# A change to a kernel

A Trainium2 kernel in raw Bass. Each change is traced through the code before it is run; then its result is given, and at the end why.

## The inputs

From the reference program:

~~~python
kernel_name = 'mk_flamingo_gated_d1_seqx_r2_e673a0'
~~~

The reference program's inputs, by name, type and shape:

~~~text
x: float32 [2, 2048, 512]
ctx_1024: float32 [2, 128, 512]
mask_BxS2_bk0: bool [2, 128]
g_xattn: float32 [1]
g_ffn: float32 [1]
L0_xattn_rms_scale: float32 [512]
L0_xattn_q_w: float32 [4, 512, 128]
L0_xattn_kv_w: float32 [2, 1, 512, 128]
L0_xattn_out_w: float32 [4, 128, 512]
L0_ffn_w_gate: float32 [1536, 512]
L0_ffn_w_up: float32 [1536, 512]
L0_ffn_w_down: float32 [512, 1536]
~~~

## The kernel

This version passes the check below. Parts that the changes do not touch are left out, as marked.

~~~python
import concourse.bass as bass
from concourse import mybir
from contextlib import ExitStack
P = 128
BATCH, SEQ, D = 2, 2048, 512
CTX, NH, HD = 128, 4, 128
FF = 1536
BLOCK = 32
KD = D // P
OT = FF // P
TILES = BATCH * SEQ // P
CHUNK = 512
TPC = CHUNK // P
CHUNKS = TILES // TPC
PAIR = 2 * CHUNK
UPC = OT // 2
UNITS = CHUNKS * UPC
# ... lines 18 to 21 left out
LEAD = 8
KB = 1024
def at(n):
    return n + 1 + LEAD
def flamingo_kernel(nc, x, ctx_in, mask, g_xattn, g_ffn, rms_scale, q_w, kv_w, out_w, w_gate, w_up, w_down,
# ... lines 27 to 29 left out
    ALU, ACT, AX = mybir.AluOpType, mybir.ActivationFunctionType, mybir.AxisListType
    SIZE = {F32: 4, F16: 2, I16: 2, U16: 2, I32: 4, U8: 1}
    h_dram = nc.dram_tensor("h_scratch", (CHUNKS, P, TPC, D), F32, kind="Internal").ap()
    g_dram = nc.dram_tensor("gate_scratch", (UNITS, P, PAIR), F32, kind="Internal").ap()
    u_dram = nc.dram_tensor("up_scratch", (UNITS, P, PAIR), F32, kind="Internal").ap()
    wg_dram = nc.dram_tensor("w_gate_parts", (OT, P, 2, KD, P), F16, kind="Internal").ap()
    wu_dram = nc.dram_tensor("w_up_parts", (OT, P, 2, KD, P), F16, kind="Internal").ap()
    wd_dram = nc.dram_tensor("w_down_parts", (3, KD, P, 2, KD, P), F16, kind="Internal").ap()
    es = ExitStack()
    with es:
        arena = es.enter_context(nc.sbuf_tensor("arena", [P, 207 * KB // 4], F32))
# ... lines 41 to 43 left out
        def view(at_byte, shape, dt):
            n = SIZE[dt]
            for s in shape:
                n *= s
            assert at_byte % 4 == 0 and n % 4 == 0 and at_byte + n <= 207 * KB, (at_byte, shape)
            v = arena[:, at_byte // 4:(at_byte + n) // 4]
            if dt != F32:
                v = v.bitcast(dt)
            if len(shape) > 1:
                names = "abcde"[:len(shape)]
                v = v.rearrange(f"p ({' '.join(names)}) -> p {' '.join(names)}",
                                **{c: s for c, s in zip(names[1:], shape[1:])})
            return v
        H = view(0, [TILES, D], F32)
        class Small:
            top = 204 * KB
            end = 207 * KB
        def small(shape, dt=F32):
            n = SIZE[dt]
            for s in shape:
                n *= s
            if n % 4:
                v = view(Small.top, [2], dt)[:, 0:1]
                n = 4
            else:
                v = view(Small.top, shape, dt)
            Small.top += n
            assert Small.top <= Small.end
            return v
        ident = small([P])
        ident16 = small([P], F16)
        gates = small([2])
        w_row, w_all = small([3]), small([3])
        w_pow, w_scale, w_undo = small([3]), small([3]), small([3])
        x_row, x_all = small([1]), small([1])
        g_row, g_all = small([2]), small([2])
        gg_row, gg_all = small([1]), small([1])
        u_row, u_all = small([1]), small([1])
        p_row, p_all = small([1]), small([1])
        s_x, s_g, s_gg, s_u, s_p = (small([1]) for _ in range(5))
        i_x, i_g, i_gg, i_u, i_p = (small([1]) for _ in range(5))
# ... lines 85 to 91 stand in the diff
        p_acc, p_peak = small([2]), small([UNITS])
        WRAW = view(144 * KB, [OT, D], F32)
        W_HI = view(88 * KB, [2, 3, D], F16)
        W_QI = view(94 * KB, [2, 3, D], I16)
        W_LO = view(94 * KB, [2, 3, D], F16)
        W_T = view(100 * KB, [4, 2, KD, P], F16)
        V_RAW = view(184 * KB, [3, D], F32)
        V_QI = view(190 * KB, [3, D], I16)
        V_LO = view(190 * KB, [3, D], F16)
        V_HI = view(193 * KB, [3, D], F16)
        V_T = view(196 * KB, [3, 2, KD, P], F16)
        M_RAW = view(152 * KB, [2, 2, D], F32)
        M_SUM = view(194 * KB, [2, M_GROUPS * 2], F32)
        STATS = 64 * KB
        BN_X = view(STATS, [TILES, 6], F32)
        BN_H = view(STATS + 768, [TILES, 6], F32)
        st = [view(STATS + 1536 + 128 * i, [TILES], F32) for i in range(20)]
        mean_x, var_x, r_x, ra, rb, rc, rd, hmax, hmin, mean_h, var_h, r_h, c_h, nmr_x = st[:14]
        bn_c = view(STATS + 1536 + 2560, [BATCH, 6], F32)
        W_BMAX, W_RECIP, W_BSCALE = (view(STATS + 4672 + 768 * i, [OT, D // BLOCK], F32) for i in range(3))
        RK = view(STATS + 6976, [2, HD // 2], F32)
        QC = view(72 * KB, [2, NH, CHUNK], F32)
        QS = view(88 * KB, [2, NH, CHUNK], F32)
# ... lines 115 to 117 left out
        XTC = view(136 * KB, [2, 2, KD, CHUNK], F16)
# ... lines 119 to 129 left out
        TAB = view(186 * KB, [2, 2, CHUNK], F32)
        CX = view(194 * KB, [BATCH, D], F32)
        CXT = view(198 * KB, [KD, CTX], F32)
        VT = view(200 * KB, [BATCH, CTX], F32)
        KN = view(201 * KB, [BATCH, CTX], F32)
        KR = view(202 * KB, [BATCH, HD], F32)
        KR2 = view(198 * KB, [BATCH, HD], F32)
        KM = view(199 * KB, [2, BATCH, HD // 2], F32)
        MB = view(203 * KB, [BATCH, CTX], F32)
        a0 = STATS + 1536 + 2560 + 64
        MU8 = view(a0, [BATCH, CTX], U8)
        RMS = view(a0 + 256, [KD], F32)
        st_c = [view(a0 + 288 + 8 * i, [BATCH], F32) for i in range(6)]
        NMX = view(a0 + 352, [2, NH], F32)
        RSUM = view(a0 + 384, [2, NH], F32)
        RINV = view(a0 + 416, [2, NH], F32)
        v_row, v_all = view(a0 + 448, [2], F32), view(a0 + 456, [2], F32)
        v_pow, v_scale, v_undo = (view(a0 + 464 + 8 * i, [2], F32) for i in range(3))
        v_sum = view(a0 + 500, [BATCH], F32)
        q_undo, o_gate = view(a0 + 488, [1], F32), view(a0 + 492, [1], F32)
        XT = view(72 * KB, [CHUNKS, 2, KD, CHUNK], F16)
        G = view(0, [UNITS, PAIR], I16)
        W = view(136 * KB, [OT, 2, KD, P], F16)
        STG = view(160 * KB, [3, 2, CHUNK], F32)
        XI = view(172 * KB, [TPC, D], I16)
        XH = view(176 * KB, [TPC, D], F16)
        XL = view(180 * KB, [TPC, D], F16)
        GB = view(172 * KB, [6, PAIR], F32)
        SQ = view(196 * KB, [2, PAIR], U16)
        GQ = view(200 * KB, [2, PAIR], I16)
        LU = view(96 * KB, [UPC, PAIR], F32)
        UR = view(172 * KB, [6, PAIR], F32)
        U0 = view(132 * KB, [UPC, PAIR], I16)
        UA = view(196 * KB, [3, PAIR], I16)
        AB = view(120 * KB, [3, PAIR], I16)
        OH = view(96 * KB, [2, OT, CHUNK], F16)
        OL = view(120 * KB, [2, OT, CHUNK], F16)
        WD = view(144 * KB, [3, KD, 2, KD, P], F16)
        UB = view(168 * KB, [3, PAIR], F32)
        HB = view(180 * KB, [2, TPC, D], F32)
        UI = view(196 * KB, [2, PAIR], I16)
        OI = view(200 * KB, [2, PAIR], I16)
        def col(v, n):
            return v[:, bass.ds(n, 1)]
# ... lines 174 to 195 left out
        asteps = sem("scalar_steps")
        psteps = sem("tensor_steps")
        gsteps = sem("gpsimd_steps")
        peaks = sem("peaks_over_partitions")
        counted = {}
        def event(name):
            counted[name] = sem(name)
            return counted[name]
        wq_ready, ws_ready, whi_ready, wlo_ready, wtrans, wt_ready = (event(n) for n in (
            "wq_ready", "ws_ready", "whi_ready", "wlo_ready", "w_transposed", "wt_ready"))
        w_summed, wb_ready = event("w_summed"), event("wb_ready")
        xn_ready, xn_trans, xtc_hi, xtc_lo, q_ready, roped = (event(n) for n in (
            "xn_ready", "xn_transposed", "xtc_hi", "xtc_lo", "q_ready", "roped"))
        scores_ready, masked, max_ready, exp_ready, inv_ready, probs_ready = (event(n) for n in (
            "scores_ready", "masked", "max_ready", "exp_ready", "inv_ready", "probs_ready"))
        probs_trans, pt_hi, pt_lo, attn_ready, h_ready, h_stats = (event(n) for n in (
# ... lines 212 to 218 stand in the diff
        ua_ready, pab_ready, pab2_ready, p_peaked, p_folded = (event(n) for n in (
            "ua_ready", "pab_ready", "pab2_ready", "p_peaked", "p_folded"))
        ui_ready, oi_ready, oh_ready, ol_ready, down_ready, y_ready = (event(n) for n in (
            "ui_ready", "oi_ready", "oh_ready", "ol_ready", "down_ready", "y_ready"))
        block = es.enter_context(nc.Block())
        marks = {}
        up_src = w_up.rearrange("(g s p) d -> g p s d", p=P, s=3)
        down_src = w_down.rearrange("(j p) (s d) -> j p s d", p=P, d=D)
        flat_src = [w_up.rearrange("(p q) d -> p (q d)", p=P), w_down.rearrange("(p q) f -> p (q f)", p=P)]
        x_src = x.rearrange("b (c t p) d -> (b c) p t d", p=P, t=TPC)
        out_dst = out.rearrange("b (c t p) d -> (b c) p t d", p=P, t=TPC)
        def ahead(j, i, d):
            if isinstance(j, int) and 8 * j + i + d >= TILES:
                return None
            e, tt = divmod(i + d, TPC)
            return j * 2 + e, e % 2, tt, (j + e // 2) // 2
        @block.vector
        def _(dve):
            for name, s in counted.items():
                if name in DVE_EVENTS:
                    dve.sem_inc(s, LEAD)
            n_steps = [0]
            def step(ins, mark=None):
# ... lines 242 to 244 left out
                if mark:
                    marks[mark] = n_steps[0]
            def rsqrt(y, a, root, t, mark, act_step):
                marks[mark] = n_steps[0]
# ... lines 249 to 305 left out
            for g in range(4):
                dve.wait_ge(ld_w[g], 16)
                step(nc.vector.tensor_reduce(
                    W_BMAX[:, 3 * g:3 * g + 3, :].rearrange("p t b -> p (t b)"),
                    by_block(WRAW[:, 3 * g:3 * g + 3]), axis=AX.X, op=ALU.max, apply_absolute_value=True))
            step(nc.vector.tensor_reduce(w_row[:, 0:1], W_BMAX, axis=AX.XY, op=ALU.max), "w_row")
# ... lines 312 to 337 left out
            power_scale(w_all[:, 0:1], w_pow[:, 0:1], w_scale[:, 0:1], w_undo[:, 0:1])
# ... lines 339 to 344 left out
            step(nc.vector.tensor_reduce(v_row[:, 1:2], v_sum, axis=AX.X, op=ALU.max), "vw_row")
# ... lines 346 to 378 left out
            def mask_and_max(c, tt, b):
# ... lines 380 to 386 left out
                nc.vector.tensor_reduce(NMX[:, s, :], SC[:, s], axis=AX.X, op=ALU.max,
                                        negate=True).then_inc(max_ready, 1)
            def normalise(c, tt):
# ... lines 390 to 393 left out
                nc.vector.tensor_tensor(EX[:, s], EX[:, s], RINV[:, s, :].unsqueeze(2).broadcast_to([P, NH, CTX]),
                                        ALU.mult).then_inc(probs_ready, 1)
# ... lines 396 to 410 left out
            def residual(c, tt):
                m = c * TPC + tt
                dve.wait_ge(attn_ready, at(m))
                nc.vector.scalar_tensor_tensor(H[:, m, :], banks[OB][:, :], o_gate, H[:, m, :],
                                               ALU.mult, ALU.add).then_inc(h_ready, 1)
            def statistics(c, tt):
                m = c * TPC + tt
                dve.wait_ge(h_ready, at(m))
                nc.vector.bn_stats(BN_H[:, m, :], H[:, m, :])
                nc.vector.tensor_reduce(col(hmax, m), H[:, m, :], axis=AX.X, op=ALU.max)
                nc.vector.tensor_reduce(col(hmin, m), H[:, m, :], axis=AX.X, op=ALU.min).then_inc(h_stats, 1)
            def slot(j, i):
                c, par, tt, b = ahead(j, i, 0)
                nxt, row, head = ahead(j, i, 1), ahead(j, i, ROW_AHEAD), ahead(j, i, HEAD_AHEAD)
# ... lines 425 to 436 left out
                if row:
                    xt_low(*row[:3])
# ... lines 439 to 447 left out
            for i in range(4):
                dve.wait_ge(st_w[i], 16 * OT // 4)
# ... lines 450 to 460 left out
            with dve.Fori(0, CHUNKS // 2 - 2) as j:
                for i in range(2 * TPC):
                    slot(j, i)
            for j in (CHUNKS // 2 - 2, CHUNKS // 2 - 1):
                for i in range(2 * TPC):
                    slot(j, i)
                    if (j, i) == (CHUNKS // 2 - 1, 0):
                        dve.wait_ge(peaks, PK["w_up_down"])
                        power_scale(w_all[:, 1:3], w_pow[:, 1:3], w_scale[:, 1:3], w_undo[:, 1:3])
                if j == CHUNKS // 2 - 2:
                    dve.wait_ge(w_summed, at(4 * M_GROUPS - 1))
                    for m in range(2):
                        step(nc.vector.tensor_reduce(w_row[:, m + 1:m + 2], M_SUM[:, m], axis=AX.X, op=ALU.max),
                             "w_rows")
            statistics(CHUNKS - 1, TPC - 1)
            dve.wait_ge(h_stats, at(TILES - 1))
            moments(BN_H, mean_h, var_h, ra, rb)
            step(nc.vector.tensor_scalar(ra, var_h, 1e-5, None, ALU.add))
            rsqrt(r_h, ra, rb, rd, "var_h", AS["root_var_h"])
            step(nc.vector.tensor_tensor(ra, hmax, mean_h, ALU.subtract))
            step(nc.vector.tensor_tensor(rb, mean_h, hmin, ALU.subtract))
            step(nc.vector.tensor_tensor(ra, ra, rb, ALU.max))
            step(nc.vector.tensor_tensor(ra, ra, r_h, ALU.mult))
            step(nc.vector.tensor_reduce(x_row, ra, axis=AX.X, op=ALU.max), "x_row")
            dve.wait_ge(peaks, PK["x"])
            scale_of(s_x, i_x, x_all, QMAX)
            step(nc.vector.tensor_scalar(c_h, r_h, i_x, None, ALU.mult))
            def quantise_row(n, s):
                dve.wait_ge(x_trans, at(n - TPC))
                nc.vector.tensor_scalar(XI[:, s, :], H[:, n, :], col(mean_h, n), col(c_h, n),
                                        ALU.subtract, ALU.mult).then_inc(xi_ready, 1)
                dve.wait_ge(xi_ready, at(n))
# ... lines 493 to 505 stand in the diff
                quantise_row(TPC + tt, tt)
            step(nc.vector.tensor_scalar(d_g, w_undo[:, 0:1], s_x, None, ALU.mult))
            step(nc.vector.tensor_scalar(d_u, w_undo[:, 1:2], s_x, None, ALU.mult))
            step(nc.vector.memset(gg_run, 0.0))
            step(nc.vector.memset(p_acc, 0.0))
            def block_scales(c, m):
                dve.wait_ge(ld_v, (c + 1) * 16)
                bmax, recip, scale = W_BMAX[:, 0:3], W_RECIP[:, 0:3], W_BSCALE[:, 0:3]
                nc.vector.tensor_reduce(bmax.rearrange("p t b -> p (t b)"), by_block(V_RAW), axis=AX.X, op=ALU.max,
                                        apply_absolute_value=True).then_inc(wb_ready, 1)
                dve.wait_ge(wb_ready, at(c * 4))
                nc.vector.tensor_scalar(scale, bmax, 1.0 / QMAX4, TINY, ALU.mult, ALU.max).then_inc(wb_ready, 1)
                dve.wait_ge(wb_ready, at(c * 4 + 1))
                nc.vector.reciprocal(recip, scale).then_inc(wb_ready, 1)
                dve.wait_ge(wb_ready, at(c * 4 + 2))
                nc.vector.tensor_scalar(scale, scale, w_scale[:, m:m + 1], None, ALU.mult).then_inc(wb_ready, 1)
                dve.wait_ge(wb_ready, at(c * 4 + 3))
# ... lines 523 to 529 stand in the diff
                    if k == 3:
                        weights_low(c + 4, V_RAW, V_LO, V_HI)
                    if rows and k >= 2:
                        quantise_row((c + 2) * TPC + k - 2, k - 2)
            with dve.Fori(0, 4) as c:
                gate_chunk(c, 1, True)
            with dve.Fori(4, CHUNKS - 2) as c:
                gate_chunk(c, 2, True)
            for c in (CHUNKS - 2, CHUNKS - 1):
                gate_chunk(c, 2, False)
            dve.wait_ge(stg_peaked, at(UNITS - 1))
            step(nc.vector.tensor_reduce(g_row[:, 0:1], g_peak, axis=AX.X, op=ALU.max))
            step(nc.vector.tensor_reduce(g_row[:, 1:2], g_top, axis=AX.X, op=ALU.max), "g_row")
            dve.wait_ge(peaks, PK["gate"])
            step(nc.vector.tensor_scalar(tmp1[:, 0:1], g_all[:, 0:1], d_g, None, ALU.mult))
            scale_of(s_g, i_g, tmp1[:, 0:1], QMAX)
            step(nc.vector.tensor_scalar(c_g, i_g, d_g, None, ALU.mult), "c_g")
            dve.wait_ge(asteps, AS["top_sig"])
            step(nc.vector.tensor_scalar(top_sq, top_sig, 65536.0, 65535.0, ALU.mult, ALU.min))
            step(nc.vector.tensor_tensor(top_g, top_i, top_sq, ALU.mult))
            with dve.Fori(0, CHUNKS // 2) as c:
                for k in range(2 * UPC):
                    q = c * (2 * UPC) + k
                    dve.wait_ge(sig_ready, at(q))
                    nc.vector.tensor_scalar(SQ[:, k % 2, :], GB[:, k % 6, :], 65536.0, 65535.0, ALU.mult,
                                            ALU.min).then_inc(sq_ready, 1)
# ... lines 556 to 568 stand in the diff
            step(nc.vector.tensor_reduce(gg_row, gg_run, axis=AX.X, op=ALU.max))
            step(nc.vector.tensor_tensor(gg_row, gg_row, top_g, ALU.max), "gg_row")
            dve.wait_ge(peaks, PK["product"])
            step(nc.vector.tensor_scalar(tmp1[:, 1:2], s_g, 1.0 / 65536.0, None, ALU.mult))
            step(nc.vector.tensor_scalar(tmp1[:, 2:3], gg_all, tmp1[:, 1:2], None, ALU.mult))
            scale_of(s_gg, i_gg, tmp1[:, 2:3], QMAX)
            step(nc.vector.tensor_scalar(c_gg, i_gg, tmp1[:, 1:2], None, ALU.mult))
            def second_half(c, late=False):
                for k in range(2 * UPC):
                    q = c * (2 * UPC) + k
# ... lines 579 to 594 stand in the diff
            scale_of(s_u, i_u, tmp1[:, 0:1], QMAX)
            step(nc.vector.tensor_scalar(c_u, i_u, d_u, None, ALU.mult), "c_u")
            dve.wait_ge(gg_ready, at(UNITS - 1))
            def product_peaks(i, unused):
                for k in range(UPC):
                    n = i * UPC + k
                    q = peak_chunk(i) * UPC + k
                    s = k % 3
                    dve.wait_ge(p_peaked, at(n - 1))
                    if k in DVE_ABS:
                        nc.vector.scalar_tensor_tensor(AB[:, s, :], G[:, q, :], -1.0, G[:, q, :], ALU.mult,
                                                       ALU.max).then_inc(pab2_ready, 1)
                        dve.wait_ge(pab2_ready, at(i * len(DVE_ABS) + DVE_ABS.index(k)))
                    else:
                        dve.wait_ge(pab_ready, at(i * len(ACT_ABS) + ACT_ABS.index(k)))
                    dve.wait_ge(ua_ready, at(n))
                    nc.vector.tensor_copy(col(p_peak, n), p_acc[:, 1 - k % 2:2 - k % 2]).then_inc(p_folded, 1)
                    nc.vector.tensor_tensor_reduce(unused[:, k], AB[:, s, :], UA[:, s, :], 1.0, 0.0, op0=ALU.mult,
                                                   op1=ALU.max, accum_out=p_acc[:, k % 2:k % 2 + 1]) \
                        .then_inc(p_peaked, 1)
            product_peaks(0, LU)
            with dve.Fori(1, CHUNKS - 1) as i:
                product_peaks(i, UR)
            product_peaks(CHUNKS - 1, LU)
            step(nc.vector.tensor_tensor(tmp1[:, 0:1], s_gg, s_u, ALU.mult))
            dve.wait_ge(p_peaked, at(UNITS - 1))
            dve.wait_ge(p_folded, at(UNITS - 1))
            step(nc.vector.tensor_reduce(p_row, p_peak, axis=AX.X, op=ALU.max))
            step(nc.vector.tensor_tensor(p_row, p_row, p_acc[:, 1:2], ALU.max), "p_row")
            dve.wait_ge(peaks, PK["output"])
            step(nc.vector.tensor_scalar(tmp1[:, 1:2], p_all, tmp1[:, 0:1], None, ALU.mult))
            scale_of(s_p, i_p, tmp1[:, 1:2], QMAX)
            step(nc.vector.tensor_scalar(c_p, tmp1[:, 0:1], i_p, None, ALU.mult))
            def product_units(c, par, ups=None):
                for k in range(UPC):
                    q, s = c * UPC + k, k % 2
                    up = UI[:, s, :] if ups is None else ups[:, k]
                    dve.wait_ge(ui_ready, at(q))
                    nc.vector.scalar_tensor_tensor(OI[:, s, :], G[:, q, :], c_p, up, ALU.mult,
# ... lines 634 to 653 left out
            with dve.Fori(0, CHUNKS // 2 - 1) as j:
# ... lines 655 to 662 left out
        def _(act):
            for name, s in counted.items():
                if name in ACT_EVENTS:
                    act.sem_inc(s, LEAD)
# ... lines 667 to 671 left out
            def root_of(mark, name, out_, in_):
                act.wait_ge(steps, marks[mark])
# ... lines 674 to 733 left out
            def norm_tile(c, tt):
                n = c * TPC + tt
                act.wait_ge(xn_trans, at(n - TPC))
                nc.scalar.activation(XN[:, tt, :], H[:, n, :], ACT.Identity, bias=col(nmr_x, n),
                                     scale=col(r_x, n)).then_inc(xn_ready, 1)
# ... lines 739 to 758 left out
            for i in range(4):
                act.wait_ge(st_w[i], 16 * OT // 4)
# ... lines 761 to 775 left out
            def slot(j, i):
                c, par, tt, b = ahead(j, i, 0)
                nxt, row, norm = ahead(j, i, 1), ahead(j, i, ROW_AHEAD), ahead(j, i, ROW_AHEAD + 1)
                take_pt(c, tt)
                if row:
                    take_xt(*row[:3])
# ... lines 782 to 785 left out
                if not isinstance(j, int) or j < M_GROUPS // 2:
                    g, (m, half) = j * 2 + i // 4, divmod(i % 4, 2)
                    if i % 4 == 0:
                        act.wait_ge(ld_peak, (g + 1) * 32)
                    piece = M_RAW[:, m, half]
                    nc.scalar.activation(piece, piece, ACT.Abs,
                                         accum_out=col(M_SUM[:, m], g * 2 + half)).then_inc(w_summed, 1)
            with act.Fori(0, CHUNKS // 2 - 2) as j:
                for i in range(2 * TPC):
                    slot(j, i)
            for j in (CHUNKS // 2 - 2, CHUNKS // 2 - 1):
                for i in range(2 * TPC):
                    slot(j, i)
            nc.scalar.activation(st_c[4], ident[:, 0:BATCH], ACT.Sqrt)
            root_of("var_h", "root_var_h", rb, ra)
            def take_x(n, c, tt, bank=XB):
                act.wait_ge(x_trans, at(n))
                nc.scalar.activation(XT[:, c, :, :, tt * P:(tt + 1) * P], bank16[bank],
                                     ACT.Copy).then_inc(xt_ready, 1)
            def take_v(c, s):
# ... lines 806 to 812 stand in the diff
                    nc.scalar.activation(LU[:, k, bass.ts(o % 2, CHUNK)], banks[o % MM][:, :],
# ... lines 814 to 820 stand in the diff
                take_x(tt, 0, tt, FIRST_XB[tt % 2])
            def gate_chunk(c, rows=True):
                for o in range(OT):
                    take_mm(c, o)
                    if o == 5:
                        weights_high(c + 4, V_RAW, V_HI, 1)
                    if o in V_AT:
                        take_v(c, V_AT.index(o))
                    if rows and o % 3 == 1:
                        take_x((c + 1) * TPC + o // 3, c + 1, o // 3)
            with act.Fori(0, CHUNKS - 1) as c:
                gate_chunk(c)
            gate_chunk(CHUNKS - 1, rows=False)
            act.wait_ge(steps, marks["c_g"])
            step(nc.scalar.activation(top_i, g_all[:, 1:2], ACT.Copy, scale=c_g), "top_i")
            act.wait_ge(asteps, AS["top_i"])
            step(nc.scalar.activation(top_sig, top_i, ACT.Sigmoid, scale=s_g), "top_sig")
            for s in range(3):
                act.wait_ge(st_wt[s], (CHUNKS + 1) * 16)
            with act.Fori(0, CHUNKS // 2) as c:
                for k in range(2 * UPC):
# ... lines 842 to 849 stand in the diff
            def second_half(c, late=False):
                for k in range(2 * UPC):
                    q = c * (2 * UPC) + k
                    if k < 3:
# ... lines 854 to 860 stand in the diff
            act.wait_ge(steps, marks["c_u"])
            def absolutes(i):
                for k in range(UPC):
                    n = i * UPC + k
                    q = peak_chunk(i) * UPC + k
                    late = isinstance(i, int) and i == 0
                    act.wait_ge(p_peaked, at(n - 3))
                    if k in ACT_ABS:
                        nc.scalar.activation(AB[:, k % 3, :], G[:, q, :], ACT.Abs).then_inc(pab_ready, 1)
                    if not late:
                        act.wait_ge(ld_ur[k], i * 16)
                    nc.scalar.activation(UA[:, k % 3, :], (LU if late else UR)[:, k], ACT.Abs,
                                         scale=c_u).then_inc(ua_ready, 1)
            act.wait_ge(gg_ready, at(UNITS - 1))
            act.wait_ge(st_lu, 16 * UPC)
            absolutes(0)
            with act.Fori(1, CHUNKS - 1) as i:
# ... lines 878 to 881 left out
            act.wait_ge(p_peaked, at(UNITS - 1))
            with act.Fori(1, CHUNKS) as c:
# ... lines 884 to 889 left out
        def _(pe):
            for name, s in counted.items():
                if name in PE_EVENTS:
                    pe.sem_inc(s, LEAD)
# ... lines 894 to 931 left out
            for n in range(OT):
                g, s = n // 3, n % 3
                transpose_weights(g, n, W_HI[:, g % 2, s], W_LO[:, g % 2, s], 4 + n % 2, n - 2)
            pe.wait_ge(wt_ready, at(OT - 1))
# ... lines 936 to 963 left out
            def probs(c, tt):
                m, s = c * TPC + tt, tt % 2
                pe.wait_ge(probs_ready, at(m))
# ... lines 967 to 970 left out
            def output(c, tt, b):
                m, s = c * TPC + tt, tt % 2
                pe.wait_ge(pt_lo, at(m))
                pe.wait_ge(h_ready, at(m - 1))
# ... lines 975 to 981 left out
            def slot(j, i):
                c, par, tt, b = ahead(j, i, 0)
                row, head, score = ahead(j, i, ROW_AHEAD), ahead(j, i, HEAD_AHEAD), ahead(j, i, 2)
                probs(c, tt)
                if row:
                    transposes(row[0], row[2])
# ... lines 988 to 1003 left out
            with pe.Fori(0, CHUNKS // 2 - 2) as j:
# ... lines 1005 to 1009 left out
            def transpose_x(n, tt, bank=XB, freed=1):
                pe.wait_ge(xl_ready, at(n))
# ... lines 1012 to 1016 left out
            def product(c, cx, o):
                n = c * OT + o
                pe.wait_ge(stg_ready, at(n - MM))
# ... lines 1020 to 1025 left out
                last.then_inc(mm_ready, 1)
            for tt in range(TPC):
                transpose_x(tt, tt, FIRST_XB[tt % 2], 2)
            def gate_chunk(c, rows=True):
                pe.wait_ge(xt_ready, at(c * TPC + TPC - 1))
                for o in range(OT):
                    product(c, c, o)
# ... lines 1033 to 1039 left out
            with pe.Fori(0, CHUNKS - 1) as c:
                gate_chunk(c)
            gate_chunk(CHUNKS - 1, rows=False)
            with pe.Fori(0, CHUNKS) as c:
                for o in range(OT):
                    if o % 4 == 0:
                        pe.wait_ge(ld_wu[o // 4], 16)
                    product(c + CHUNKS, c, o)
            def down(c, par):
                for tt in range(TPC):
# ... lines 1050 to 1052 left out
                    for o in range(OT):
                        if tt == 0 and o % 2 == 0:
                            pe.wait_ge(ol_ready, at(c * UPC + o // 2))
                        for part, a in ((OH, 0), (OH, 1), (OL, 0)):
                            last = nc.tensor.matmul(banks[par * TPC + tt][:, :],
                                                    part[:, par, o, tt * P:(tt + 1) * P],
                                                    WD[:, o // KD, :, a, o % KD, :],
                                                    start=i == 0, stop=i == 3 * OT - 1)
                            i += 1
                    last.then_inc(down_ready, 1)
            pe.wait_ge(ld_wd, 48)
            pe.wait_ge(stg_ready, at(2 * CHUNKS * OT - 1))
            for o in range(OT):
                pe.wait_ge(ol_ready, at(o // 2))
                for tt in range(TPC):
                    for i, (part, a) in enumerate(((OH, 0), (OH, 1), (OL, 0))):
                        last = nc.tensor.matmul(banks[tt][:, :], part[:, 0, o, tt * P:(tt + 1) * P],
                                                WD[:, o // KD, :, a, o % KD, :], start=(o, i) == (0, 0),
                                                stop=(o, i) == (OT - 1, 2))
                    if o == OT - 1:
                        last.then_inc(down_ready, 1)
            down(1, 1)
            with pe.Fori(1, CHUNKS // 2) as j:
                down(j * 2, 0)
# ... lines 1077 to 1082 stand in the diff
            for m in (ident, ident16):
                pool.affine_select(out=m, in_=m, compare_op=ALU.not_equal, fill=1.0, base=0,
                                   pattern=[[-1, P]], channel_multiplier=1).then_inc(idents, 1)
            RMAX = bass.bass_isa.ReduceOp.max
            def over_partitions(mark, row, all_):
                pool.wait_ge(steps, marks[mark])
                pool.partition_all_reduce(all_, row, P, RMAX).then_inc(peaks, 1)
            pool.wait_ge(asteps, AS["qsum"])
            pool.partition_all_reduce(v_all[:, 0:1], v_row[:, 0:1], P, RMAX).then_inc(peaks, 1)
            over_partitions("w_row", w_row[:, 0:1], w_all[:, 0:1])
            pool.wait_ge(asteps, AS["qwh"])
            nc.gpsimd.tensor_tensor(QWP[:, 1], QW, QWP[:, 0], ALU.subtract).then_inc(gsteps, 1)
            over_partitions("vw_row", v_row[:, 1:2], v_all[:, 1:2])
# ... lines 1096 to 1105 stand in the diff
                sp.sem_inc(s, 16)
            for dst, src in ((CX, ctx_in.rearrange("b s d -> s b d")),
                             (KVW[:, 0], kv_w[0, 0].rearrange("(k p) h -> p k h", p=P)),
                             (KVW[:, 1], kv_w[1, 0].rearrange("(k p) h -> p k h", p=P)),
                             (MU8, mask.partition_broadcast(P)),
                             (RK, rope_k),
                             (gates[:, 0:1], g_xattn.partition_broadcast(P)),
                             (gates[:, 1:2], g_ffn.partition_broadcast(P))):
                sp.dma_start(dst, src).then_inc(ld_ctx, 16)
            sp.dma_start(RMS, rms_scale.rearrange("(k p) -> p k", p=P),
                         allow_slow_non_contiguous=True).then_inc(ld_ctx, 16)
            for n in range(NH):
                sp.dma_start(QW[:, :, n, :], q_w[n].rearrange("(k p) h -> p k h", p=P)).then_inc(ld_qw, 16)
            gate_src = w_gate.rearrange("(g s p) d -> g p s d", p=P, s=3)
            for g in range(4):
                sp.dma_start(WRAW[:, 3 * g:3 * g + 3], gate_src[g]).then_inc(ld_w[g], 16)
            sp.dma_start(OW, out_w.rearrange("n h d -> h n d")).then_inc(ld_ow, 16)
            for c in range(CHUNKS):
                sp.dma_start(H[:, c * TPC:(c + 1) * TPC, :], x_src[c]).then_inc(ld_x[c], 16)
            for n in range(OT):
# ... lines 1126 to 1130 left out
            with sp.Fori(0, CHUNKS // 2 - 1) as j:
                for par in range(2):
                    c = j * 2 + par
                    sp.wait_ge(w_summed, at(c * 4 - 1))
                    for m in range(2):
                        sp.dma_start(M_RAW[:, m].rearrange("p a b -> p (a b)"),
                                     flat_src[m][:, bass.ts(c, 2 * D)]).then_inc(ld_peak, 16)
                    sp.wait_ge(roped, at(c * NH + NH - 1))
                    sp.dma_start(TAB[:, par], rope_q[c + 2]).then_inc(ld_tab[par], 16)
                    sp.wait_ge(h_ready, at(c * TPC + TPC - 1))
                    sp.dma_start(h_dram[c], H[:, bass.ds(c * TPC, TPC), :]).then_inc(st_h, 16)
# ... lines 1142 to 1145 left out
            for i in range(4):
                sp.wait_ge(st_w[i], 16 * OT // 4)
            sp.dma_start(W, wg_dram.rearrange("o p a k c -> p o a k c")).then_inc(ld_wg, 16)
            for c in (CHUNKS - 2, CHUNKS - 1):
                sp.wait_ge(h_ready, at(c * TPC + TPC - 1))
                sp.dma_start(h_dram[c], H[:, c * TPC:(c + 1) * TPC, :]).then_inc(st_h, 16)
            def store(c, k, dst, q):
                sp.wait_ge(stg_ready, at(c * OT + 2 * k + 1))
                sp.dma_start(dst[q], STG[:, k % 3].rearrange("p a b -> p (a b)")).then_inc(st_stg[k % 3], 16)
            def gate_chunk(c, parts, nxt, last=False):
                for k in range(UPC):
                    if last and k % 2:
                        i = k // 2
                        sp.wait_ge(mm_ready, at(c * OT + 4 * i + 3))
# ... lines 1160 to 1162 left out
                    if k == 3 and nxt is not None:
# ... lines 1164 to 1173 left out
            with sp.Fori(0, 3) as c:
                gate_chunk(c, up_parts(c), up_src[c + 1])
            gate_chunk(3, up_parts(3), down_src[0])
            with sp.Fori(4, CHUNKS - 1) as c:
# ... lines 1178 to 1188 left out
            for s in range(3):
                sp.wait_ge(st_stg[s], (UNITS // 3 + 1) * 16)
            def first_half(c, units):
                for k in range(2 * UPC):
                    if k in units:
                        q = c * (2 * UPC) + k + 6
                        sp.wait_ge(gg_peaked, at(q - 6))
# ... lines 1196 to 1198 left out
            with sp.Fori(0, CHUNKS // 2 - 1) as c:
                first_half(c, range(12))
            first_half(CHUNKS // 2 - 1, range(6))
            with sp.Fori(CHUNKS // 2, CHUNKS - 1) as c:
                for k in range(UPC):
                    store(c + CHUNKS, k, u_dram, c * UPC + k)
            for s in range(3):
                sp.wait_ge(st_stg[s], (UNITS // 3 + 5) * 16)
            def load_up(q, k):
                sp.dma_start(UR[:, k, :], u_dram[q]).then_inc(ld_ur[k], 16)
            for k in (3, 4, 5):
                load_up(UPC + k, k)
            for k in range(UPC):
                sp.wait_ge(stg_ready, at((2 * CHUNKS - 1) * OT + 2 * k + 1))
                sp.dma_start(u_dram[UNITS - UPC + k], LU[:, k, :]).then_inc(st_lu, 16)
            sp.wait_ge(sq2_ready, at(UNITS - 1))
# ... lines 1215 to 1221 stand in the diff
                sp.dma_start(WD[:, s], wd_dram[s].rearrange("j p a k c -> p j (a k c)")
                             if False else wd_dram[s].rearrange("j p a k c -> p j a k c")).then_inc(ld_wd, 16)
            with sp.Fori(1, CHUNKS - 2) as i:
                for k in range(UPC):
                    sp.wait_ge(p_peaked, at(i * UPC + k))
                    load_up((i + 1) * UPC + k, k)
            for k in range(UPC):
                sp.wait_ge(p_peaked, at((CHUNKS - 2) * UPC + k))
                load_up(k, k)
            sp.wait_ge(st_lu, 16 * UPC)
            sp.wait_ge(st_h, 16 * CHUNKS)
            sp.wait_ge(ui_ready, at(UPC - 1))
            for par in range(2):
                sp.dma_start(HB[:, par], h_dram[par]).then_inc(ld_hb[par], 16)
            def up_units(c):
                for k in range(UPC):
# ... lines 1238 to 1245 left out
            with sp.Fori(0, CHUNKS // 2 - 1) as j:
# ... lines 1247 to 1255 left out
            sp.wait_ge(st_out[0], (CHUNKS // 2 + 1) * 16)
            sp.wait_ge(st_out[1], (CHUNKS // 2 + TPC) * 16)
N_CTX = 8
M_GROUPS = 6
def _numbered(names):
    return {name: i + 1 for i, name in enumerate(names)}
PS = _numbered(["cxt0", "kv0", "cxt1", "kv1", "kt0", "kt1"] + [f"vw{b}{n}" for b in range(BATCH) for n in range(NH)])
AS = _numbered(["tanh", "root_c", "kvw", "cxt0", "qw", "knvt0", "cxt1", "qsum", "knvt1", "qws", "qwh", "kt0", "kt1"]
               + [f"vw{b}{n}" for b in range(BATCH) for n in range(NH)]
               + ["vsum0", "vsum1", "vws0", "vwh0", "vws1", "vwh1", "root_var_x0", "root_ms_x0", "root_var_x1", "root_ms_x1",
                  "root_var_h", "top_i", "top_sig"])
PK = _numbered(["qw", "w_gate", "vw", "w_up_down", "x", "gate", "product", "up", "output"])
CTX_KB, CTX_VB = (2, 6), (3, 7)
VWB = ((0, 1, 2, 3), (6, 7, 0, 1))
FIRST_XB = (5, 6)
X_FIRST = 12
V_AT = (9, 10, 11)
# ... lines 1273 to 1279 stand in the diff
              "sig_ready", "sig2_ready", "ua_ready", "pab_ready", "ui_ready"}
# ... lines 1281 to 1288 stand in the diff
def _rope_tables():
    import numpy as np
    half = HD // 2
    exponent = np.float32(2.0 / HD) * np.arange(half, dtype=np.float32)
    timescale = np.power(np.float32(10000.0), exponent).astype(np.float32)
    def table(first, count):
        radians = np.arange(first, first + count, dtype=np.float32)[:, None] / timescale
        r = radians.astype(np.float64)
        return np.cos(r), np.sin(r)
    c, s = table(CTX, SEQ)
    q = np.stack([np.concatenate([c, c], 1), np.concatenate([s, s], 1)], 0) * HD ** -0.5
    q = q.reshape(2, SEQ // CHUNK, CHUNK, HD).transpose(1, 3, 0, 2)
    q = np.concatenate([q] * BATCH, 0)
    c, s = table(0, CTX)
    return np.ascontiguousarray(q, np.float32), np.ascontiguousarray(np.stack([c, s], 1), np.float32)
def kernel(**inputs):
    import numpy as np
# ... lines 1306 to 1318 left out
~~~

## The check

Each version is built for the chip and then run in the instruction-level simulator with its race detector on. The run must end, and the outputs must be finite and agree with the reference within bounds. A version can fail by a data race, a semaphore race, a deadlock, NaN or inf, wrong values, a read of memory that it has not written, or a refusal by the build. The simulator fills memory that was never written with NaN and refuses most reads of bytes that still belong to an earlier tile.

## Change 1, to the kernel above

~~~diff
--- before.py
+++ after.py
@@ -85,7 +85,8 @@
         d_g, d_u = small([1]), small([1])
         c_g, c_u, c_gg, c_p, c_out = (small([1]) for _ in range(5))
         tmp1 = small([4])
-        g_peak, u_peak, g_top = (small([UNITS]) for _ in range(3))
+        g_peak, g_top = small([UNITS]), small([UNITS])
+        u_peak = small([2 * UNITS])
         top_i, top_sq = small([1], I16), small([1], U16)
         top_sig, top_g = small([1]), small([1])
         gg_acc, gg_run = small([2 * UPC]), small([2 * UPC])
@@ -212,7 +213,8 @@
             "probs_transposed", "pt_hi", "pt_lo", "attn_ready", "h_ready", "h_stats"))
         xi_ready, xh_ready, xl_ready, x_trans, xt_ready = (event(n) for n in (
             "xi_ready", "xh_ready", "xl_ready", "x_transposed", "xt_ready"))
-        mm_ready, stg_ready, stg_peaked = (event(n) for n in ("mm_ready", "stg_ready", "stg_peaked"))
+        mm_ready, stg_ready, stg_peaked, up_peaked = (event(n) for n in (
+            "mm_ready", "stg_ready", "stg_peaked", "up_peaked"))
         gi_ready, sig_ready, sq_ready, g_kept, gg_peaked, gg_folded = (event(n) for n in (
             "gi_ready", "sig_ready", "sq_ready", "g_kept", "gg_peaked", "gg_folded"))
         sig2_ready, sq2_ready, gg_ready = (event(n) for n in ("sig2_ready", "sq2_ready", "gg_ready"))
@@ -493,13 +495,17 @@
                 nc.vector.tensor_copy(XH[:, s, :], XI[:, s, :]).then_inc(xh_ready, 1)
                 dve.wait_ge(xh_ready, at(n))
                 nc.vector.tensor_tensor(XL[:, s, :], XI[:, s, :], XH[:, s, :], ALU.subtract).then_inc(xl_ready, 1)
-            def peak_of(r, k, table, top=None, late=False):
+            def peak_of_gate(r, k):
                 dve.wait_ge(stg_ready, at(r * 2 + 1))
-                unit = LU[:, k] if late else STG[:, k % 3].rearrange("p a b -> p (a b)")
-                if top is not None:
-                    nc.vector.tensor_reduce(top, unit, axis=AX.X, op=ALU.max)
-                nc.vector.tensor_reduce(table, unit, axis=AX.X, op=ALU.max,
+                unit = STG[:, k % 3].rearrange("p a b -> p (a b)")
+                nc.vector.tensor_reduce(col(g_top, r), unit, axis=AX.X, op=ALU.max)
+                nc.vector.tensor_reduce(col(g_peak, r), unit, axis=AX.X, op=ALU.max,
                                         apply_absolute_value=True).then_inc(stg_peaked, 1)
+            def peak_of_up(c, o, late=False):
+                dve.wait_ge(stg_ready, at((c + CHUNKS) * OT + o))
+                product = LU[:, o // 2, bass.ts(o % 2, CHUNK)] if late else STG[:, o // 2 % 3, o % 2, :]
+                nc.vector.tensor_reduce(col(u_peak, c * OT + o), product, axis=AX.X, op=ALU.max,
+                                        apply_absolute_value=True).then_inc(up_peaked, 1)
             for tt in range(TPC):
                 quantise_row(tt, tt)
             for tt in range(TPC):
@@ -523,7 +529,7 @@
             def gate_chunk(c, m, rows):
                 for k in range(UPC):
                     r = c * UPC + k
-                    peak_of(r, k, col(g_peak, r), col(g_top, r))
+                    peak_of_gate(r, k)
                     if k == 0:
                         block_scales(c, m)
                         quantise_weights(c + 4, V_RAW, V_QI, W_RECIP[:, 0:3], W_BSCALE[:, 0:3], 1)
@@ -556,13 +562,10 @@
                     if k == 0:
                         dve.wait_ge(gg_folded, at(c - 1))
                     dve.wait_ge(sq_ready, at(q))
-                    nc.vector.tensor_copy(G[:, q, :], GQ[:, k % 2, :]).then_inc(g_kept, 1)
+                    peak_of_up(c, k)
                     nc.vector.tensor_tensor_reduce(GB[:, k % 6, :], GQ[:, k % 2, :], SQ[:, k % 2, :], -1.0, 0.0,
                                                    op0=ALU.mult, op1=ALU.max,
                                                    accum_out=gg_acc[:, k:k + 1]).then_inc(gg_peaked, 1)
-                    if k % 2:
-                        r = c * UPC + k // 2
-                        peak_of(r + UNITS, k // 2, col(u_peak, r))
                 dve.wait_ge(gg_peaked, at(c * (2 * UPC) + 2 * UPC - 1))
                 nc.vector.tensor_tensor(gg_run, gg_run, gg_acc, ALU.max).then_inc(gg_folded, 1)
             dve.wait_ge(gg_folded, at(CHUNKS // 2 - 1))
@@ -579,16 +582,14 @@
                     dve.wait_ge(sig2_ready, at(q))
                     nc.vector.tensor_scalar(SQ[:, k % 2, :], GB[:, k % 3, :], 65536.0, 65535.0, ALU.mult,
                                             ALU.min).then_inc(sq2_ready, 1)
+                    peak_of_up(c + CHUNKS // 2, k, late)
                     dve.wait_ge(sq2_ready, at(q))
                     nc.vector.scalar_tensor_tensor(G[:, q, :], SQ[:, k % 2, :], c_gg, G[:, q, :], ALU.mult,
                                                    ALU.mult).then_inc(gg_ready, 1)
-                    if k % 2:
-                        r = c * UPC + k // 2 + UNITS // 2
-                        peak_of(r + UNITS, k // 2, col(u_peak, r), late=late)
             with dve.Fori(0, CHUNKS // 2 - 1) as c:
                 second_half(c)
             second_half(CHUNKS // 2 - 1, late=True)
-            dve.wait_ge(stg_peaked, at(2 * UNITS - 1))
+            dve.wait_ge(up_peaked, at(2 * UNITS - 1))
             step(nc.vector.tensor_reduce(u_row, u_peak, axis=AX.X, op=ALU.max), "u_row")
             dve.wait_ge(peaks, PK["up"])
             step(nc.vector.tensor_scalar(tmp1[:, 0:1], u_all, d_u, None, ALU.mult))
@@ -806,7 +807,7 @@
                 act.wait_ge(wtrans, at((c + 4) * 3 + s))
                 act.wait_ge(st_wt[s], (c + 1) * 16)
                 nc.scalar.activation(V_T[:, s], bank16[WB], ACT.Copy).then_inc(wt_ready, 1)
-            def take_mm(c, o, late=False):
+            def take_mm(c, o, up=False, late=False):
                 n, k = c * OT + o, o // 2
                 act.wait_ge(mm_ready, at(n))
                 if late:
@@ -814,7 +815,10 @@
                                          ACT.Copy).then_inc(stg_ready, 1)
                     return
                 if o % 2 == 0:
-                    act.wait_ge(stg_peaked, at(c * UPC + k - 3))
+                    if up:
+                        act.wait_ge(up_peaked, at((c - CHUNKS) * OT + o - 5))
+                    else:
+                        act.wait_ge(stg_peaked, at(c * UPC + k - 3))
                     act.wait_ge(st_stg[k % 3], (c * (UPC // 3) + k // 3 + 1) * 16)
                 nc.scalar.activation(STG[:, k % 3, o % 2, :], banks[o % MM][:, :], ACT.Copy).then_inc(stg_ready, 1)
             for tt in range(TPC):
@@ -842,8 +846,9 @@
                     q = c * (2 * UPC) + k
                     act.wait_ge(ld_gb[k % 6], (c * 2 + k // 6 + 1) * 16)
                     act.wait_ge(gg_peaked, at(q - 2))
+                    act.wait_ge(g_kept, at(q - 2))
                     nc.scalar.activation(GQ[:, k % 2, :], GB[:, k % 6, :], ACT.Copy, scale=c_g).then_inc(gi_ready, 1)
-                    take_mm(c + CHUNKS, k)
+                    take_mm(c + CHUNKS, k, up=True)
                     act.wait_ge(gi_ready, at(q))
                     nc.scalar.activation(GB[:, k % 6, :], GQ[:, k % 2, :], ACT.Sigmoid, scale=s_g).then_inc(sig_ready, 1)
             act.wait_ge(g_kept, at(UNITS - 1))
@@ -854,7 +859,7 @@
                         act.wait_ge(gg_peaked, at(UNITS - 1))
                     act.wait_ge(sq2_ready, at(q - 3))
                     nc.scalar.activation(GB[:, k % 3, :], G[:, q, :], ACT.Sigmoid, scale=s_g).then_inc(sig2_ready, 1)
-                    take_mm(c + CHUNKS + CHUNKS // 2, k, late=late)
+                    take_mm(c + CHUNKS + CHUNKS // 2, k, up=True, late=late)
             with act.Fori(0, CHUNKS // 2 - 1) as c:
                 second_half(c)
             second_half(CHUNKS // 2 - 1, late=True)
@@ -1077,6 +1082,7 @@
                 down(j * 2 + 1, 1)
         @block.gpsimd
         def _(pool):
+            pool.sem_inc(g_kept, LEAD)
             pool.memset(ident, 0.0).then_inc(idents, 1)
             pool.memset(ident16, 0.0).then_inc(idents, 1)
             pool.wait_ge(idents, 2)
@@ -1096,10 +1102,17 @@
             for b in range(BATCH):
                 pool.wait_ge(asteps, AS[f"vwh{b}"])
                 nc.gpsimd.tensor_tensor(VWP[:, b, 1], VW[:, b], VWP[:, b, 0], ALU.subtract).then_inc(gsteps, 1)
-            for mark, row, all_ in (("w_rows", w_row[:, 1:3], w_all[:, 1:3]), ("x_row", x_row, x_all),
-                                    ("g_row", g_row, g_all), ("gg_row", gg_row, gg_all), ("u_row", u_row, u_all),
-                                    ("p_row", p_row, p_all)):
-                over_partitions(mark, row, all_)
+            over_partitions("w_rows", w_row[:, 1:3], w_all[:, 1:3])
+            over_partitions("x_row", x_row, x_all)
+            over_partitions("g_row", g_row, g_all)
+            with pool.Fori(0, CHUNKS // 2) as c:
+                for k in range(2 * UPC):
+                    q = c * (2 * UPC) + k
+                    pool.wait_ge(gi_ready, at(q))
+                    nc.gpsimd.tensor_copy(G[:, q, :], GQ[:, k % 2, :]).then_inc(g_kept, 1)
+            over_partitions("gg_row", gg_row, gg_all)
+            over_partitions("u_row", u_row, u_all)
+            over_partitions("p_row", p_row, p_all)
         @block.sync
         def _(sp):
             for s in st_wt + st_stg + st_out:
@@ -1215,7 +1228,7 @@
             for k in range(3):
                 load_up(UPC + k, k)
             sp.wait_ge(mm_ready, at(2 * CHUNKS * OT - 1))
-            sp.wait_ge(stg_peaked, at(2 * UNITS - 1))
+            sp.wait_ge(up_peaked, at(2 * UNITS - 1))
             for s in range(3):
                 sp.wait_ge(st_stg[s], (4 * CHUNKS - 1) * 16)
             for s in range(3):
@@ -1273,7 +1286,7 @@
 ROW_AHEAD, HEAD_AHEAD = 9, 5
 XN_SCALE = 1024.0
 PROB_SCALE = 4096.0
-DVE_ABS, ACT_ABS = (1, 3, 5), (0, 2, 4)
+DVE_ABS, ACT_ABS = (2, 5), (0, 1, 3, 4)
 def peak_chunk(i):
     return {0: CHUNKS - 1, CHUNKS - 1: 0}[i] if isinstance(i, int) and i in (0, CHUNKS - 1) else i
 ACT_EVENTS = {"w_summed", "whi_ready", "wt_ready", "xn_ready", "xtc_hi", "exp_ready", "pt_hi", "xt_ready", "stg_ready", "gi_ready",
@@ -1281,8 +1294,8 @@
 PE_EVENTS = {"w_transposed", "xn_transposed", "q_ready", "scores_ready", "probs_transposed", "attn_ready",
              "x_transposed", "mm_ready", "down_ready"}
 DVE_EVENTS = {"wb_ready", "wq_ready", "ws_ready", "wlo_ready", "xtc_lo", "pt_lo", "roped", "masked", "max_ready", "inv_ready",
-              "probs_ready", "h_ready", "h_stats", "xi_ready", "xh_ready", "xl_ready", "stg_peaked",
-              "sq_ready", "g_kept", "gg_peaked", "gg_folded", "sq2_ready", "gg_ready", "pab2_ready", "p_peaked", "p_folded",
+              "probs_ready", "h_ready", "h_stats", "xi_ready", "xh_ready", "xl_ready", "stg_peaked", "up_peaked",
+              "sq_ready", "gg_peaked", "gg_folded", "sq2_ready", "gg_ready", "pab2_ready", "p_peaked", "p_folded",
               "oi_ready", "oh_ready", "ol_ready", "y_ready"}
 _INS = ["x", "ctx_1024", "mask_BxS2_bk0", "g_xattn", "g_ffn", "L0_xattn_rms_scale", "L0_xattn_q_w", "L0_xattn_kv_w",
         "L0_xattn_out_w", "L0_ffn_w_gate", "L0_ffn_w_up", "L0_ffn_w_down"]
~~~

### Trace

**Step 1. The hunks in order.**
- `u_peak` grows from 48 to 96 columns in the `small` area; `g_peak` and `g_top` stay at 48.
- A new semaphore `up_peaked` is created.
- `peak_of` splits into `peak_of_gate` (unit of 1024, `stg_peaked`) and `peak_of_up` (half unit of 512, `up_peaked`).
- The DVE gate chunk calls `peak_of_gate`.
- First half on DVE: the copy GQ to G leaves, and `peak_of_up(c, k)` sits between the `sq_ready` wait and the product reduce.
- Second half on DVE: `peak_of_up` each k, and the final wait becomes `up_peaked`.
- `take_mm` gains `up` and waits `up_peaked` instead of `stg_peaked`.
- ACT adds `act.wait_ge(g_kept, at(q - 2))` and passes `up=True`.
- Pool gives `g_kept` its LEAD and runs the G copy in a loop between `g_row` and `gg_row`.
- SP waits `up_peaked` before loading WD.
- `DVE_ABS` becomes (2, 5) and `ACT_ABS` (0, 1, 3, 4). The event sets follow.

**Step 2. Space.** The small area is 3072 bytes. ident and ident16 take 768; gates 8 gives 776; the w values 24 + 36 give 836; x, g, gg, u, p rows 48 give 884; s and i 40 give 924; d and c 28 give 952; tmp1 gives 968. Three old tables would give 1544, and the new ones (192 + 192 + 384) give 1736. The top values add 16, `gg_acc`/`gg_run` 96, `p_acc`/`p_peak` 200: total 2048. It fits. The highest column is 7·12 + 11 = 95, inside 96.

**Step 3. Does each up peak read the right product?** First half, c=0, k=0: ACT runs `take_mm(8, 0)`, the stg_ready event number 96. DVE waits `at((0 + 8) * 12 + 0)` = at(96) and reads STG[0, 0]. k=7: STG slot 3 % 3 = 0, half 1; `take_mm` writes slot k//2 % 3 = 0, half 1. Second half, c=3, k=11: peak_of_up(7, 11, late) waits at(191) and reads LU[5], columns 512 to 1023, which is what the late branch writes. All 96 columns are written once, and `u_row` follows `up_peaked` at(95), that is 96 increments over LEAD.

**Step 4. Is STG freed safely?** At even o, slot k%3 last held unit k−3, products o−6 and o−5. The wait is `up_peaked, at((c - CHUNKS) * OT + o - 5)`. For c=8, o=6 it is at(1), both halves read. For c=9, o=0 it is at(7), the products 6 and 7 of slot 0 in the previous chunk. Right.

For c=8 and o=0, 2, 4 the waits are at(−5), at(−3), at(−1), values 4, 6, 8, which LEAD alone meets. Could the gate peaks of units 45 to 47 still be reading those slots? Before its first half ACT does `act.wait_ge(steps, marks["c_g"])`, and DVE reaches `c_g` only behind `dve.wait_ge(stg_peaked, at(UNITS - 1))`. That closes the handover; the DMA side keeps its `st_stg` wait.

**Step 5. GQ slots with a second reader.** ACT writes GQ[k%2] for q. The readers of q−2 are the DVE product reduce (`gg_peaked, at(q - 2)`), the Pool copy (`g_kept, at(q - 2)`), and ACT's own sigmoid, whose `sig_ready` DVE took before counting `gg_peaked`. Since 12 is even, k%2 matches q%2 over loop edges. q=0 and 1 wait for 7 and 8, which `pool.sem_inc(g_kept, LEAD)` gives. `g_kept` has left DVE_EVENTS, so LEAD arrives once, and only Pool increments it. Total is 8 + 48 = at(47) = 56.

**Step 6. Is the DVE read of GQ still after its write?** DVE waits `sig_ready` at(q), and the sigmoid waits `gi_ready` at(q). Pool waits `gi_ready` at(q) itself. Both are ordered.

**Step 7. What lies under G when Pool writes it?** G is 48 slots of 2 KiB, bytes 0 to 96 KiB. Below 72 KiB lie H and the statistics. Their DVE readers come before `g_row`, which Pool waits on in `over_partitions("g_row", ...)`; ACT readers come before the `gi_ready` increment in ACT order. The stores of H to `h_dram` have their ordering in left-out SP lines, if there; DVE's printed first half has no `st_h` wait, so any such order reached old DVE through ACT's `ld_gb` wait or an earlier DVE wait. Pool inherits both through `gi_ready` and `g_row`.

From 72 KiB, G covers XT chunks 0 to 2, from q=36 on. PE reads those in up chunks 8, 9, 10. The old writer was ordered by its `stg_ready` waits on DVE, now lost to Pool. Yet gi of q=36 follows `take_mm(10, 11)` on ACT, which waited `mm_ready` at(131), the last product of chunk 10. At q=47 the same holds. No race with PE.

**Step 8. G after the copy.** ACT does `act.wait_ge(g_kept, at(UNITS - 1))` ahead of the second half, and its sigmoid raises `sig2_ready`; DVE's in-place write of G[q] waits on that. The GQ bytes are reused by UA and OI later, behind the same wait.

**Step 9. A cycle among the engines?** ACT at q: gi needs g_kept(q−2) and gg_peaked(q−2); `take_mm` needs up peak q−5 and the PE; then sigmoid. DVE at q: sig_ready(q) already follows take_mm(k), so the `stg_ready` wait is met. Pool needs only gi(q). PE needs stg_ready n−MM. In the second half, DVE at q waits take_mm of q, which needs up peak q−5, which DVE has issued; ACT's sigmoid needs sq2_ready(q−3). The late branch waits on no peak. Pool reaches `gg_row` after copy 47, and of the Pool copies DVE's `gg_row` needs only those that let ACT go on, 0 to 45. SP's stores still count `stg_ready`. No cycle appears.

**Step 10. DVE neighbours.** SQ(q) is written, `sq_ready` at(q) is waited, the peak runs, then the reduce reads SQ. SQ's reuse at q+2 is covered by sig_ready behind gg_peaked(q). In the second half the peak stands between SQ and its `sq2_ready` wait, and touches neither SQ nor G.

**Step 11. WD over STG.** WD covers 144 to 168 KiB and STG starts at 160. SP waits `up_peaked` at(95), the last `mm_ready` and all `st_stg`. Gate peaks were finished long before.

**Step 12. The absolute split.** ACT writes AB slots 0, 1, 0, 1 for k=0, 1, 3, 4 after p_peaked(n−3); DVE writes slot 2 for k=2, 5 after p_peaked(n−1). The counts are i·4+index and i·2+index on both sides: i=1, k=3 gives at(6), and ACT has incremented 4+3=7 times. It agrees.

**Step 13. Legality.** The Pool copy is int16 SBUF to SBUF, touching no PSUM; the GPSIMD page of the Trainium skill lists `tensor_copy` among its operations. That page also warns that consecutive Pool instructions are no barrier between cores; the copies write distinct slots and read none written by Pool, so it does not bite. int16 is exact in fp32.

**Step 14. Weighing.** No fault was found. The riskiest new access is Pool's write of G[36..47] over XT chunks 0 to 2, closed by `act.wait_ge(mm_ready, at(n))` in ACT order ahead of `gi_ready`. What remains is what orders the stores of H to `h_dram` and any build limit on the Pool loop. The forecast is a pass.

Verdict before the run: it passes the check (chance of passing: 88 in 100).

### Result

The version passed the check.

## Why change 1 passed

A near version failed with a data race:

~~~text
RaceCondition: Single-core race (core 0)
WRITE(arena) without proper synchronization with prior op WRITE(arena) which is DVE instruction #946, but this WRITE is only synchronized with DVE instructions through #944.
Prior Instruction I-2148 : DVE TensorReduce out=[dt.float32@arena_set:R[DVE_tmp_2153][[52992, 128], [1, 1]]] in=[dt.float32@arena_set+41472:[[52992, 128], [1, 512]]] op=AluOpType.max axis=AxisListType.X apply_absolute_value=True  update:S[up_peaked]++1
Current Instruction I-7998 :  PL TensorCopy out=[dt.int16@arena_set:R[Pool_tmp_8005][[105984, 128], [1, 1024]]] in=[dt.int16@arena_set+102400:[[105984, 128], [1, 1024]]]  update:S[g_kept]++1
~~~

From that version to this one:

~~~diff
--- before.py
+++ after.py
@@ -87,4 +87,5 @@
         tmp1 = small([4])
         g_peak, g_top = small([UNITS]), small([UNITS])
+        u_peak = small([2 * UNITS])
         top_i, top_sq = small([1], I16), small([1], U16)
         top_sig, top_g = small([1]), small([1])
@@ -148,5 +149,4 @@
         v_sum = view(a0 + 500, [BATCH], F32)
         q_undo, o_gate = view(a0 + 488, [1], F32), view(a0 + 492, [1], F32)
-        u_peak = view(STATS, [2 * UNITS], F32)
         XT = view(72 * KB, [CHUNKS, 2, KD, CHUNK], F16)
         G = view(0, [UNITS, PAIR], I16)
~~~

Pool's `nc.gpsimd.tensor_copy(G[:, q, :], GQ[:, k % 2, :])` fills G, bytes 0 to 96 KiB, while DVE stores one u_peak column per product. In its loop Pool waits only for `gi_ready`, which puts it behind DVE's product reduce of q − 2 (ACT's `gg_peaked, at(q - 2)`) but not behind the peaks of q − 1 and q. `u_peak = small([2 * UNITS])` keeps it correct, because the small area starts at 204 KiB, outside G.

The near version had `view(STATS, [2 * UNITS], F32)`, at 64 KiB. A G slot is 2 KiB, so that is the first 384 bytes of G[32]. Its message names both writers: DVE's `TensorReduce` updating `up_peaked`, whose input at element 41472 is byte 162 KiB, STG slot 0, second half (k = 1 or 7); and Pool's `TensorCopy` from byte 200 KiB, GQ[0] (even q). Likely this is Pool's q = 32 against the peak at k = 7 of the same chunk; the registers hide the exact outputs. Even if ordered, the layout would let G[32] overwrite peaks already stored, and later peaks overwrite gate values.

The deciding rule, unordered writes to shared bytes, comes from the message; the overlap comes from the code. The starting kernel had u_peak in the small area too.

The trace in hindsight. The forecast was right. Step 2 decided it, by placing the 96 columns in the small area (968 + 768 = 1736, total 2048 of 3072 bytes). It checked only the size; no step said outright that u_peak lies apart from G, and step 14 ranked the XT overlap as riskiest instead. Step 7 did go through what lies under G. Step 7 left open what orders the stores of H to `h_dram`, and step 14 kept the build limit on the Pool loop open. The pass settles the build question and finds no race over the `h_dram` stores in the simulator. A chip run of this version: not run.

To carry over. When a copy into a large overlaid buffer moves to another engine, list every small table still being written during that copy and check its byte range against the buffer's slots.
